# Causal attention followed by a product-key expert layer over sixteen batches

A Trainium2 kernel in raw Bass, and a series of changes to it. Each change is traced through the code, then its result is given.

The kernel software-pipelines 16 batches: a prologue starts batches 0 to 2, and each `iteration(i, ...)` scores the experts of batch i, forms the attention probabilities of batch i + 1, takes the score maxima of batch i + 2, projects batch i + 3 and finishes batch i - 1. `schedule` runs iteration 0, a hardware loop over 1 to 12, and four peeled iterations. PE does all matmuls and transposes into eight PSUM banks: three two-bank tensors `score[0]` to `score[2]`, whose last one also carries the attention scores as `att`, and two one-bank tensors `misc[0]` and `misc[1]`. ScalarE copies PSUM out and takes the exponentials, VectorE selects and masks, GpSimd does elementwise work, and the sync engine moves data. Only hand-written semaphores order the engines; `at` and `every` turn a batch number into the count to wait for.

## The inputs

The reference program's inputs, by name, type and shape:

~~~text
L0_attn_x: float32 [16, 256, 128]
L0_attn_w_attn: float32 [128, 144]
L0_attn_w_proj: float32 [128, 128]
L0_ffn_gamma: float32 [128]
L0_ffn_wq: float32 [1024, 128]
L0_ffn_keys: float32 [8, 32, 2, 64]
L0_ffn_table_down: float32 [8192, 128]
L0_ffn_table_up: float32 [8192, 128]
~~~

## The kernel

This version passes the check below. Parts that the changes do not touch are left out, as marked.

~~~python
import concourse.bass as bass
from concourse import mybir
from contextlib import ExitStack
FP32 = mybir.dt.float32
BF16 = mybir.dt.bfloat16
FP16 = mybir.dt.float16
ALU = mybir.AluOpType
ACT = mybir.ActivationFunctionType
AX = mybir.AxisListType
P = 128
BATCHES, T, D = 16, 256, 128
TILES = T // P
H, HD = 16, 8
FH, KEYS, DK = 8, 32, 64
EXPERTS = KEYS * KEYS
CH = EXPERTS // P
TOPK = 16
LISTS = 2 * FH
LN_EPS = 1e-5
MASKED = -float(2 ** 100)
LOWEST = -3.0e38
SIM_PEAK = float(2 ** 15)
Q_PIECE = (0, 0, 0, 1, 1, 2)
K_PIECE = (0, 1, 2, 0, 1, 0)
STACK = len(Q_PIECE) * HD
PAIR_BLOCKS = ((0, 1, 16), (1, 1, 8), (2, 2, 5), (4, 4, 3), (8, 8, 1))
PAIRS = sum(na * nb for _, na, nb in PAIR_BLOCKS)
BANK = 512
MAX_STEPS = 12
BUFS = 3
def later(batch):
    return not isinstance(batch, int) or batch > 0
def held(eng, value):
    return value if isinstance(value, int) else eng.to_reg(value)
def build(nc, x, w_attn, w_proj, gamma, wq, keys, down, up, consts, out):
    ctx = ExitStack()
    with ctx:
        def sb(name, shape, dt=FP32):
            return ctx.enter_context(nc.sbuf_tensor(name, shape, dt))
        raised = {}
        def signal(name, per_batch=1):
            sem = ctx.enter_context(nc.semaphore(name))
            raised[sem] = per_batch
            return sem
        def at(sem, batch, n):
            return batch * raised[sem] + n
        def every(sem, batch):
            return at(sem, batch, raised[sem])
        q_scratch = nc.dram_tensor("q_scratch", (P, 3, T), BF16, kind="Internal").ap()
        SEL = P + 2 * BANK + T
# ... lines 51 to 121 left out
        acc = sb("acc", [P, TILES, EXPERTS])
        act_t = sb("act_t", [P, CH, T])
        gated_t = sb("gated_t", [P, CH, T])
        fin = sb("fin", [P, TILES, D])
        consts_f, wqs, keyt, wkey_sq, all_ones = [
            prob[:, :, :].rearrange("p a b -> p (a b)")[0:rows, end - width:end] for rows, width, end in (
                (P, SEL + EXPERTS, SEL + EXPERTS), (DK, LISTS * D, 6 * EXPERTS), (DK, LISTS * KEYS, 13 * BANK),
                (P, LISTS * KEYS, 14 * BANK), (P, P, 15 * BANK))]
        score = [ctx.enter_context(nc.psum_tensor(f"score{n}", [P, EXPERTS], FP32)) for n in range(BUFS)]
        att = [score[2][:, n * BANK:(n + 1) * BANK] for n in range(2)]
        misc = [ctx.enter_context(nc.psum_tensor(f"misc{n}", [P, BANK], FP32)) for n in range(2)]
        weights_in = signal("weights_in")
        wa_in = signal("wa_in")
        ident_in = signal("ident_in")
        consts_in = signal("consts_in")
        ones_in = signal("ones_in")
        setup_pool = signal("setup_pool", 5)
        setup_dve = signal("setup_dve")
        wkey_made = signal("wkey_made")
# ... lines 141 to 189 left out
        KEY_STEPS = 3 * LISTS
        PAIR_STEPS = len(PAIR_BLOCKS) + 1 + 3 * FH + 1
# ... lines 192 to 211 left out
        def schedule(eng, prologue, iteration):
            prologue()
            iteration(0, d=False, f=True, a=True, m=True, p=True)
            with eng.Fori(1, BATCHES - 3) as i:
                iteration(i, d=True, f=True, a=True, m=True, p=True)
            iteration(BATCHES - 3, d=True, f=True, a=True, m=True, p=False)
            iteration(BATCHES - 2, d=True, f=True, a=True, m=False, p=False)
            iteration(BATCHES - 1, d=True, f=True, a=False, m=False, p=False)
            iteration(BATCHES, d=True, f=False, a=False, m=False, p=False)
        @block.sync
        def _(eng):
            x_v = x.rearrange("b (j p) d -> b p j d", p=P)
            out_v = out.rearrange("b (j p) d -> b p j d", p=P)
            def load_x(b):
                value = held(eng, at(xhat_made, b, 0))
                if later(b):
                    eng.wait_ge(setup_dve, 1)
                    eng.wait_ge(xhat_made, value)
                eng.dma_start(xin[:, :, :], x_v[b]).then_inc(x_in, 16)
# ... lines 231 to 246 left out
            def look_ahead(b):
# ... lines 248 to 251 left out
                for c in range(len(K_PIECE)):
                    eng.dma_start(k_ahead[c * HD:(c + 1) * HD, :],
                                  qk_piece[D - 2 * HD:D - HD, K_PIECE[c], T:2 * T]).then_inc(ahead_in, 16)
                eng.wait_ge(scratch_in, stored)
                view = q_scratch.rearrange("(h d) s t -> s d h t", d=HD)
                for c in range(len(Q_PIECE)):
                    eng.dma_start(q_ahead[c * HD:(c + 1) * HD, :, :], view[Q_PIECE[c]]).then_inc(ahead_in, 16)
            def stack_pieces(b):
                used = held(eng, at(att_scores, b, 0))
# ... lines 261 to 263 left out
                for c in range(len(K_PIECE)):
                    eng.dma_start(k_stack[c * HD:(c + 1) * HD, :],
                                  qk_piece[D - 2 * HD:D - HD, K_PIECE[c], T:2 * T]).then_inc(stack_in, 16)
                eng.wait_ge(scratch_in, stored)
                view = q_scratch.rearrange("(h d) s t -> s d h t", d=HD)
                for c in range(len(Q_PIECE)):
                    eng.dma_start(q_stack[c * HD:(c + 1) * HD, :, :], view[Q_PIECE[c]]).then_inc(stack_in, 16)
            def place_max_row(b):
                value = held(eng, every(max_t_made, b))
                used = held(eng, at(att_scores, b, 0))
                eng.wait_ge(max_t_made, value)
                if later(b):
                    eng.wait_ge(att_scores, used)
                row = q_stack[STACK:STACK + 1, :, :].rearrange("o h (j t) -> o (h j) t", t=P)
                eng.dma_start(row, max_t[:, :]).then_inc(max_row_in, 16)
            def store(b):
                value = held(eng, every(fin_made, b))
                eng.wait_ge(setup_dve, 1)
                eng.wait_ge(fin_made, value)
                eng.dma_start(out_v[b], fin[:, :, :]).then_inc(out_stored, 16)
            def prologue():
                load_x(0)
                eng.dma_start(ident[:, :], consts[:, 0:P]).then_inc(ident_in, 16)
                eng.dma_start(wa[:, :], w_attn).then_inc(wa_in, 16)
                eng.dma_start(consts_f, consts).then_inc(consts_in, 16)
                load_x(1)
                for dst, src in ((wp[:, :], w_proj), (gam[:, :], gamma), (wqs[:, :], wq.rearrange("k l d -> k (l d)")),
                                 (keyt[:, :], keys), (wdt[:, :], down),
                                 (wu[:, :, :], up.rearrange("(c p) d -> p c d", p=P))):
                    eng.dma_start(dst, src).then_inc(weights_in, 16)
                eng.wait_ge(setup_dve, 3)
                eng.dma_start(k_stack[STACK:STACK + 1, :], ones_row).then_inc(ones_in, 16)
                store_pieces(0)
                look_ahead(0)
                stack_pieces(0)
                load_residual(0)
                load_x(2)
                store_pieces(1)
                look_ahead(1)
                place_max_row(0)
                stack_pieces(1)
                store_pieces(2)
                look_ahead(2)
                place_max_row(1)
            def iteration(i, d, f, a, m, p):
                if a:
                    load_residual(i + 1)
                if p:
                    load_x(i + 3)
                if m:
                    stack_pieces(i + 2)
                    place_max_row(i + 2)
                if p:
                    store_pieces(i + 3)
                    look_ahead(i + 3)
                if d:
                    store(i - 1)
# ... lines 321 to 323 left out
        def _(eng):
# ... lines 325 to 365 left out
            def add_head(b, j, h):
                eng.wait_ge(prob_masked, at(prob_masked, b, j * FH + h + 1))
                if h == 1:
                    if later(b):
# ... lines 370 to 375 left out
            def prologue():
                eng.memset(half_neg[:, :], -0.5).then_inc(setup_pool, 1)
                eng.memset(v_blocks[:, :, :], 0.0).then_inc(setup_pool, 1)
                eng.memset(one_blocks[:, :], 0.0).then_inc(setup_pool, 1)
                eng.memset(all_ones[:, :], 1.0).then_inc(setup_pool, 1)
                eng.wait_ge(setup_pool, 4)
                eng.memset(one_blocks[:, :].rearrange("p (m w) -> p m w", m=4)[:, :, 0:HD],
                           1.0).then_inc(setup_pool, 1)
                make_xhat(0)
                make_xhat(1)
                qk_low_piece(0)
                qk_low_piece(1)
                make_xhat(2)
                eng.wait_ge(unit_step, 3)
                eng.tensor_tensor(unit_inv[:, :], unit[:, :], half_neg[:, 0:1], ALU.pow).then_inc(unit_step, 1)
                make_xn(0)
                sim_low_piece(0, 0)
                sim_low_piece(0, 1)
                qk_low_piece(2)
            def iteration(i, d, f, a, m, p):
                if a:
                    make_xn(i + 1)
                if p:
                    make_xhat(i + 3)
                if a:
                    sim_low_piece(i + 1, 0)
                    sim_low_piece(i + 1, 1)
                if f:
                    add_head(i, 0, 1)
                    add_head(i, 0, 2)
                    add_head(i, 0, 3)
                if p:
                    qk_low_piece(i + 3)
                if f:
                    for h in range(4, FH):
                        add_head(i, 0, h)
                if f and a:
                    for h in range(1, FH):
                        add_head(i, 1, h)
            schedule(eng, prologue, iteration)
        @block.scalar
        def _(eng):
            def xhat_back(b):
                eng.wait_ge(xhat_tp, every(xhat_tp, b))
                if later(b):
                    eng.wait_ge(v_made, at(v_made, b, 0))
                eng.activation(xhat_t[:, :], misc[0][:, 0:T], ACT.Copy).then_inc(xhat_t_made, 1)
            def qk_high_piece(b):
                eng.wait_ge(qk_made, every(qk_made, b))
                if later(b):
                    eng.wait_ge(stack_in, at(stack_in, b, 0))
                    eng.wait_ge(ahead_in, at(ahead_in, b, 0))
                    eng.wait_ge(scratch_in, at(scratch_in, b, 0))
                eng.activation(qk_piece[:, 0, :], misc[1][:, :], ACT.Copy).then_inc(qk_high, 1)
            def qk_middle_piece(b):
                eng.wait_ge(qk_rest_made, every(qk_rest_made, b))
                eng.activation(qk_piece[:, 1, :], qk_rest[:, :], ACT.Copy).then_inc(qk_middle, 1)
            def v_back(b):
                eng.wait_ge(v_made, every(v_made, b))
                if later(b):
                    eng.wait_ge(v_copied, at(v_copied, b, 0))
                eng.activation(v_next[:, :, :], misc[0][:, 0:TILES * HD].rearrange("p (j e) -> p j e", e=HD),
                               ACT.Copy).then_inc(v_next_made, 1)
            def copy_v(b):
                if later(b):
                    eng.wait_ge(av_made, at(av_made, b, 0))
                else:
                    eng.wait_ge(setup_pool, 5)
                eng.wait_ge(v_next_made, every(v_next_made, b))
                eng.activation(v_blocks[:, :, :].rearrange("p j (m w) -> p j m w", m=4)[:, :, :, 0:HD],
                               v_next[:, :, :].unsqueeze(2).broadcast_to([P, TILES, 4, HD]),
                               ACT.Copy).then_inc(v_copied, 1)
            def max_scores_back(b, u):
                eng.wait_ge(max_scores, at(max_scores, b, u + 1))
                if u == 0 and later(b):
                    eng.wait_ge(max_step, at(max_step, b, 0))
                if u < 4:
                    dst = halves[0][:, 4 * u:4 * u + 4, 0, :]
                    src = att[u % 2][:, :].rearrange("p (h k) -> p h k", h=4)
                else:
                    dst = late_scores[:, 2 * (u - 4):2 * (u - 3), :].rearrange("p h k -> p (h k)")
                    src = att[u % 2][:, :]
                eng.activation(dst, src, ACT.Copy).then_inc(max_kept, 1)
            def max_back(b):
                eng.wait_ge(max_tp, every(max_tp, b))
                if later(b):
                    eng.wait_ge(max_row_in, at(max_row_in, b, 0))
                eng.activation(max_t[:, :], misc[0][0:H * TILES, 0:P], ACT.Copy).then_inc(max_t_made, 1)
            def att_exp(b, u):
                if u == 0 and later(b):
                    eng.wait_ge(av_made, at(av_made, b, 0))
                eng.wait_ge(att_scores, at(att_scores, b, u + 1))
                if u < 8:
                    dst = probs0[:, 2 * u:2 * u + 2, :].rearrange("p h t -> p (h t)")
                else:
                    dst = probs1[:, 4 * (u - 8):4 * (u - 7), :].rearrange("p h t -> p (h t)")
                eng.activation(dst, att[u % 2][:, :], ACT.Exp, scale=float(HD) ** -0.5).then_inc(att_probs, 1)
            def age_x2(b):
                eng.wait_ge(x2_copied, every(x2_copied, b))
                if later(b):
                    eng.wait_ge(fin_made, at(fin_made, b, 0))
                eng.activation(x2_aged[:, :, :], x2_kept[:, :, :], ACT.Copy).then_inc(x2_moved, 1)
            def copy_x2(b):
                eng.wait_ge(x2_made, every(x2_made, b))
                if later(b):
                    eng.wait_ge(x2_moved, at(x2_moved, b, 0))
                eng.activation(x2_kept[:, :, :], x2[:, :, :], ACT.Copy).then_inc(x2_copied, 1)
            def xn_back(b):
                eng.wait_ge(xn_tp, every(xn_tp, b))
                if later(b):
                    eng.wait_ge(hidden, at(hidden, b, 0))
                    eng.wait_ge(sim_made, at(sim_made, b, 0))
                eng.activation(xn_t[:, :], misc[0][:, 0:T], ACT.Copy).then_inc(xn_t_made, 1)
            def sim_back(b, j):
                eng.wait_ge(sim_made, at(sim_made, b, j + 1))
                if later(b):
                    eng.wait_ge(key_step, at(key_step, b, 0))
                    eng.wait_ge(sim_low, at(sim_low, b, 0))
                eng.activation(sim[:, j, :], misc[1 - j][:, :], ACT.Copy).then_inc(sim_kept, 1)
            def sim_high_piece(b, j):
                eng.wait_ge(sim_kept, at(sim_kept, b, j + 1))
# ... lines 497 to 500 left out
            def pieces_back(b, j):
# ... lines 502 to 504 left out
                eng.activation(pieces_t[:, j, :, :].rearrange("p h t -> p (h t)"),
                               misc[j][:, :].bitcast(FP16), ACT.Copy).then_inc(piece_t_made, 1)
            def activate(b, j):
                if j == 0:
# ... lines 509 to 516 left out
            def best_exp(b, j):
# ... lines 518 to 520 left out
                eng.activation(exps[:, j, :, :].rearrange("p h k -> p (h k)"),
                               shifted[:, j, :, :].rearrange("p h k -> p (h k)"), ACT.Exp,
                               scale=unit[:, :]).then_inc(exps_made, 1)
            def log_sum(b, j):
                eng.wait_ge(total_made, at(total_made, b, j + 1))
                eng.activation(log_total[:, j, :], total[:, j, :], ACT.Ln).then_inc(log_made, 1)
            def pair_probs(b, j, h):
# ... lines 528 to 536 left out
                eng.activation(prob[:, g, :], score[g % BUFS][:, :], ACT.Exp, bias=neg_lse[:, j, h:h + 1],
                               scale=unit[:, :]).then_inc(prob_made, 1)
            def prologue():
                eng.preload_act_table_set("natural_log_exp_and_others")
                xhat_back(0)
                qk_high_piece(0)
                v_back(0)
                copy_v(0)
                qk_middle_piece(0)
                xhat_back(1)
                for u in range(MAX_STEPS):
                    max_scores_back(0, u)
                qk_high_piece(1)
                v_back(1)
                qk_middle_piece(1)
                max_back(0)
                for u in range(MAX_STEPS):
                    att_exp(0, u)
                xhat_back(2)
                for u in range(MAX_STEPS):
                    max_scores_back(1, u)
                xn_back(0)
                sim_back(0, 0)
                sim_back(0, 1)
                sim_high_piece(0, 0)
                sim_high_piece(0, 1)
                copy_v(1)
                qk_high_piece(2)
                v_back(2)
                qk_middle_piece(2)
                max_back(1)
# ... lines 568 to 632 left out
        def _(eng):
# ... lines 634 to 654 left out
            def fold_max(b, first, last):
                if first == 0:
                    eng.wait_ge(max_kept, every(max_kept, b))
                    eng.tensor_tensor(halves[0][:, :, 1, :], late_scores[:, :, 0:P], late_scores[:, :, P:T],
                                      ALU.max).then_inc(max_step, 1)
# ... lines 660 to 670 left out
                eng.tensor_reduce(neg_max[:, :, :], halves[4][:, :, :, :], AX.X, ALU.max,
                                  negate=True).then_inc(max_step, 1)
            def make_y(b):
                if later(b):
                    eng.wait_ge(proj_made, at(proj_made, b, 0))
                eng.wait_ge(av_made, every(av_made, b))
                eng.reciprocal(y_t[:, :], misc[0][:, T:2 * T]).then_inc(y_inverse, 1)
                eng.wait_ge(y_inverse, every(y_inverse, b))
                eng.tensor_tensor(y_t[:, :], misc[0][:, 0:T], y_t[:, :], ALU.mult).then_inc(y_t_made, 1)
            def make_x2(b):
                eng.wait_ge(proj_made, every(proj_made, b))
# ... lines 682 to 686 left out
                eng.tensor_tensor(x2[:, :, :].rearrange("p j d -> p (j d)"),
                                  xres[:, :, :].rearrange("p j d -> p (j d)"),
                                  misc[1][:, 0:TILES * D], ALU.add).then_inc(x2_made, 1)
                eng.wait_ge(x2_made, every(x2_made, b))
                if later(b):
# ... lines 692 to 725 left out
            def select_pairs(b, j):
# ... lines 727 to 729 left out
                for a0, na, nb in PAIR_BLOCKS:
                    dst = cand[:, :, col:col + na * nb].rearrange("p h (a b) -> p h a b", b=nb)
                    xs = top[:, j, 0:LISTS:2, a0:a0 + na].unsqueeze(3).broadcast_to([P, FH, na, nb])
                    ys = top[:, j, 1:LISTS:2, 0:nb].unsqueeze(2).broadcast_to([P, FH, na, nb])
                    eng.tensor_tensor(dst, xs, ys, ALU.add).then_inc(pair_step, 1)
                    col += na * nb
                ends = top[:, j, :, 0:TOPK:TOPK - 1].rearrange("p (h a) e -> p h a e", a=2)
                eng.tensor_reduce(size[:, j, :], ends, AX.XY, ALU.add,
                                  apply_absolute_value=True).then_inc(pair_step, 1)
                n += len(PAIR_BLOCKS)
                value = held(eng, at(pair_step, b, n))
# ... lines 741 to 766 left out
            def sum_best(b, j):
                eng.wait_ge(exps_made, at(exps_made, b, j + 1))
                eng.tensor_reduce(total[:, j, :], exps[:, j, :, :], AX.X, ALU.add).then_inc(total_made, 1)
# ... lines 770 to 775 left out
            def mask(b, j, h):
# ... lines 777 to 780 left out
                eng.scalar_tensor_tensor(prob[:, g, :], score[g % BUFS][:, :], cut[:, j, h:h + 1], prob[:, g, :],
                                         ALU.is_ge, ALU.mult).then_inc(prob_masked, 1)
            def add_late_head(h):
                g = FH + h
                eng.wait_ge(prob_masked, at(prob_masked, BATCHES - 1, g + 1))
                if h == 1:
                    eng.wait_ge(acc_tp, at(acc_tp, BATCHES - 1, 0))
# ... lines 788 to 799 left out
            def finish(b):
# ... lines 801 to 809 left out
                eng.tensor_tensor(fin[:, :, :].rearrange("p j d -> p (j d)"),
                                  residual[:, :, :].rearrange("p j d -> p (j d)"),
                                  misc[1][:, 0:TILES * D], ALU.add).then_inc(fin_made, 1)
            def prologue():
                ln1(0)
                eng.wait_ge(consts_in, 16)
                eng.tensor_copy(cb[:, :], consts_f[:, 0:SEL]).then_inc(setup_dve, 1)
                eng.tensor_copy(ident_h[:, :], consts_f[:, 0:P]).then_inc(setup_dve, 1)
                eng.tensor_copy(sel[:, :], consts_f[:, SEL:SEL + EXPERTS]).then_inc(setup_dve, 1)
                qk_remainder(0)
                ln1(1)
                qk_remainder(1)
                fold_max(0, 0, 6)
                ln1(2)
                eng.wait_ge(wkey_made, 1)
                eng.tensor_scalar(wkey[:, :], score[0][:, BANK:2 * BANK], gam[:, 0:1], None,
                                  ALU.mult).then_inc(wkey_read, 1)
                eng.wait_ge(wkey_read, 1)
                eng.tensor_tensor(wkey_sq[:, :], wkey[:, :], wkey[:, :], ALU.mult).then_inc(unit_step, 1)
                eng.wait_ge(weights_in, 6 * 16)
                eng.tensor_scalar(wdt[:, :], wdt[:, :], gam[:, 0:1], None, ALU.mult).then_inc(setup_done, 1)
                eng.wait_ge(norms_made, 1)
                eng.tensor_reduce(unit[:, :], score[0][:, 0:BANK], AX.X, ALU.max).then_inc(unit_step, 1)
                eng.wait_ge(unit_step, 2)
                eng.tensor_scalar(unit[:, :], unit[:, :], 1e-30, D / SIM_PEAK ** 2, ALU.max,
                                  ALU.mult).then_inc(unit_step, 1)
                eng.wait_ge(unit_step, 4)
                eng.tensor_scalar(wkey[:, :], wkey[:, :], unit_inv[:, :], None, ALU.mult).then_inc(setup_done, 1)
                eng.reciprocal(unit[:, :], unit_inv[:, :]).then_inc(unit_step, 1)
                eng.wait_ge(unit_step, 5)
                eng.tensor_scalar(neg_unit[:, :], unit[:, :], -1.0, None, ALU.mult).then_inc(unit_step, 1)
                make_y(0)
                make_x2(0)
                fold_max(1, 0, 6)
                qk_remainder(2)
            def iteration(i, d, f, a, m, p):
                if f:
                    select_keys(i, 0)
                if d:
                    gate(i - 1, 0)
                if f:
                    select_keys(i, 1)
                    select_pairs(i, 0)
                if a:
                    make_y(i + 1)
                if d:
                    gate(i - 1, 1)
                if a:
                    make_x2(i + 1)
                if f:
                    select_pairs(i, 1)
                    sum_best(i, 0)
                if p:
                    ln1(i + 3)
                if f:
                    log_sum_exp(i, 0)
                if m:
                    fold_max(i + 2, 0, 6)
                if f:
                    sum_best(i, 1)
                    for h in range(4):
                        mask(i, 0, h)
                    log_sum_exp(i, 1)
                    mask(i, 0, 4)
                    mask(i, 0, 5)
                if p:
                    qk_remainder(i + 3)
                if f:
                    mask(i, 0, 6)
                    mask(i, 0, 7)
                    mask(i, 1, 0)
                    if not a:
                        mask(i, 1, 1)
                        add_late_head(1)
                    for h in range(1 if a else 2, FH):
                        mask(i, 1, h)
                        if not a:
                            add_late_head(h)
                        if d and h == 4:
                            finish(i - 1)
                elif d:
                    finish(i - 1)
            schedule(eng, prologue, iteration)
        @block.tensor
        def _(eng):
            def fold_keys():
                eng.wait_ge(weights_in, 6 * 16)
                for l in range(LISTS):
                    ins = eng.matmul(score[0][:, BANK + l * KEYS:BANK + (l + 1) * KEYS], wqs[:, l * D:(l + 1) * D],
                                     keyt[:, l * KEYS:(l + 1) * KEYS], start=True, stop=True)
                ins.then_inc(wkey_made, 1)
            def two_transposes(bank, src, sig):
                for j in range(TILES):
                    ins = eng.transpose(bank[:, j * P:(j + 1) * P], src[:, j, :], ident[:, :])
                ins.then_inc(sig, 1)
            def xhat_transpose(b, reader, of_batch):
                eng.wait_ge(xhat_made, every(xhat_made, b))
                eng.wait_ge(reader, every(reader, of_batch))
                two_transposes(misc[0], xhat, xhat_tp)
            def project_qkv(b, reader, of_batch):
                eng.wait_ge(xhat_t_made, every(xhat_t_made, b))
                eng.wait_ge(reader, every(reader, of_batch))
                eng.matmul(misc[1][:, 0:T], wa[:, 0:D], xhat_t[:, :], start=True, stop=True)
                eng.matmul(misc[1][:, T:2 * T], wa[:, 2 * HD:D + 2 * HD], xhat_t[:, :],
                           start=True, stop=True).then_inc(qk_made, 1)
                for j in range(TILES):
                    ins = eng.matmul(misc[0][:, j * HD:(j + 1) * HD], xhat_t[:, j * P:(j + 1) * P],
                                     wa[:, D + HD:D + 2 * HD], start=True, stop=True)
                ins.then_inc(v_made, 1)
            def scores_for_max(b, u):
                if u == 0:
                    if later(b):
                        eng.wait_ge(att_probs, at(att_probs, b, 0))
                    eng.wait_ge(ahead_in, every(ahead_in, b))
                elif u > 1:
                    eng.wait_ge(max_kept, at(max_kept, b, u - 1))
                bank = att[u % 2]
                nh, nk, h0, j = (4, P, 4 * u, 0) if u < 4 else (2, T, 2 * (u - 4), 1)
                for n in range(nh):
                    eng.matmul(bank[:, n * nk:(n + 1) * nk], q_ahead[:, h0 + n, j * P:(j + 1) * P],
                               k_ahead[:, 0:nk], start=n == 0, stop=False)
                late = bank[:, :].rearrange("p (n k) -> p n k", k=nk)[:, :, nk - P:nk]
                ins = eng.matmul(late, ident_bf, mask_q[:, 0:nh, :], start=False, stop=True)
                ins.then_inc(max_scores, 1)
            def max_transpose(b, reader, of_batch):
                eng.wait_ge(max_step, every(max_step, b))
                eng.wait_ge(reader, every(reader, of_batch))
                eng.transpose(misc[0][0:H * TILES, 0:P], neg_max[:, :, :].rearrange("p h j -> p (h j)"),
                              ident[:, :]).then_inc(max_tp, 1)
            def scores_for_probs(b, u):
                if u == 0:
                    eng.wait_ge(stack_in, every(stack_in, b))
                    eng.wait_ge(max_row_in, every(max_row_in, b))
                    if not later(b):
                        eng.wait_ge(ones_in, 16)
                    if isinstance(b, int) and b < 2:
                        eng.wait_ge(max_kept, every(max_kept, b))
                    else:
                        eng.wait_ge(prob_masked, at(prob_masked, b - 2, TILES * FH - 1))
                elif u > 1:
                    eng.wait_ge(att_probs, at(att_probs, b, u - 1))
                bank = att[u % 2]
                if u < 8:
                    nq, k, q = T, k_stack[:, 0:P], q_stack[:, 2 * u:2 * u + 2, :]
                else:
                    nq, k, q = P, k_stack[:, P:T], q_stack[:, 4 * (u - 8):4 * (u - 7), P:T]
                eng.matmul(bank[:, :], k, q, start=True, stop=False)
                early = bank[:, :].rearrange("p (n t) -> p n t", t=nq)[:, :, 0:P]
                eng.matmul(early, ident_bf, mask_t[:, 0:BANK // nq, :], start=False, stop=True).then_inc(att_scores, 1)
            def weigh_values(b, j, reader, of_batch):
                if j == 0:
                    eng.wait_ge(v_copied, every(v_copied, b))
                    eng.wait_ge(reader, every(reader, of_batch))
                    eng.wait_ge(att_probs, at(att_probs, b, 8))
                else:
                    eng.wait_ge(att_probs, every(att_probs, b))
                for m in range(4):
                    for n in range(2):
                        for g in range(4):
                            block = (one_blocks[:, :] if n else v_blocks[:, j, :])[:, 32 * m:32 * m + 32]
                            rows = misc[0][32 * g:32 * g + 32, n * T:(n + 1) * T]
                            if j == 0:
                                eng.matmul(rows, block, probs0[:, 4 * g + m, :], start=m + n == 0, stop=False)
                            else:
                                ins = eng.matmul(rows[:, P:T], block, probs1[:, 4 * g + m, :], start=False,
                                                 stop=m + n == 4)
                if j == 1:
                    ins.then_inc(av_made, 1)
            def project_y(b, reader, of_batch):
                eng.wait_ge(y_t_made, every(y_t_made, b))
                eng.wait_ge(reader, every(reader, of_batch))
                for j in range(TILES):
                    ins = eng.matmul(misc[1][:, j * D:(j + 1) * D], y_t[:, j * P:(j + 1) * P], wp[:, :],
                                     start=True, stop=True)
                ins.then_inc(proj_made, 1)
            def xn_transpose(b, reader, of_batch):
                eng.wait_ge(xn_made, every(xn_made, b))
                eng.wait_ge(reader, every(reader, of_batch))
                two_transposes(misc[0], xn, xn_tp)
            def key_scores(b, j, reader, of_batch):
                eng.wait_ge(reader, every(reader, of_batch))
                eng.wait_ge(xn_t_made, every(xn_t_made, b))
                eng.matmul(misc[1 - j][:, :], xn_t[:, j * P:(j + 1) * P], wkey[:, :],
                           start=True, stop=True).then_inc(sim_made, 1)
            def hidden_units(b, j):
                if later(b):
                    eng.wait_ge(gated, at(gated, b - 1, j + 1))
                for c in range(CH):
                    ins = eng.matmul(score[j][:, c * P:(c + 1) * P], wdt[:, c * P:(c + 1) * P],
                                     xn_t[:, j * P:(j + 1) * P], start=True, stop=True)
                ins.then_inc(hidden, 1)
            def piece_transposes(b, j, reader, of_batch):
                eng.wait_ge(sim_kept, every(sim_kept, b))
                eng.wait_ge(reader, every(reader, of_batch))
                eng.wait_ge(sim_low, at(sim_low, b, j + 1))
                dst = misc[j][:, :].bitcast(FP16)
                for h in range(FH):
                    ins = eng.transpose(dst[:, h * P:(h + 1) * P],
                                        pieces[:, j, h, :, :].rearrange("p s k -> p (s k)"), ident_h[:, :])
                ins.then_inc(piece_tp, 1)
            def pair_scores(b, j, h, a, m):
                g = j * FH + h
                if h == 0:
                    eng.wait_ge(piece_t_made, at(piece_t_made, b, j + 1))
                if g < 2:
                    eng.wait_ge(act_made, at(act_made, b, g + 1))
                elif g == 2 and m:
                    eng.wait_ge(max_kept, every(max_kept, b + 2))
                elif g == 2 and a:
                    eng.wait_ge(att_probs, every(att_probs, b + 1))
                elif g == 2:
                    eng.wait_ge(prob_masked, at(prob_masked, b - 1, TILES * FH - 1))
                else:
                    eng.wait_ge(prob_masked, at(prob_masked, b, g - 2))
                for half in range(2):
                    cols = slice(half * BANK, (half + 1) * BANK)
                    ins = eng.matmul(score[g % BUFS][:, cols], pieces_t[:, j, h, :], sel[:, cols],
                                     start=True, stop=True)
                ins.then_inc(scores_made, 1)
            def acc_transposes(b, j):
                eng.wait_ge(prob_masked, every(prob_masked, b))
                if j == 1 and isinstance(b, int) and b == BATCHES - 1:
                    eng.wait_ge(late_added, FH - 1)
                else:
                    eng.wait_ge(acc_added, at(acc_added, b, (FH - 1) * (j + 1)))
                for c in range(CH):
                    ins = eng.transpose(score[j][:, c * P:(c + 1) * P], acc[:, j, c * P:(c + 1) * P], ident[:, :])
                ins.then_inc(acc_tp, 1)
            def expert_output(b, j, chunks, reader, of_batch):
                if j == 0 and chunks[0] == 0:
                    eng.wait_ge(reader, every(reader, of_batch))
                eng.wait_ge(gated, at(gated, b, j + 1))
                for c in chunks:
                    ins = eng.matmul(misc[1][:, j * D:(j + 1) * D], gated_t[:, c, j * P:(j + 1) * P],
                                     wu[:, c, :], start=c == 0, stop=c == CH - 1)
                if chunks[-1] == CH - 1:
                    ins.then_inc(down_made, 1)
            def prologue():
                eng.wait_ge(ident_in, 16)
                xhat_transpose(0, setup_pool, 0)
                eng.wait_ge(wa_in, 16)
                project_qkv(0, xhat_t_made, 0)
                xhat_transpose(1, v_next_made, 0)
                eng.wait_ge(setup_dve, 3)
                for u in range(MAX_STEPS):
                    scores_for_max(0, u)
                project_qkv(1, qk_rest_made, 0)
                fold_keys()
                max_transpose(0, v_next_made, 1)
                eng.wait_ge(unit_step, 1)
                eng.matmul(score[0][:, 0:BANK], all_ones[:, :], wkey_sq[:, :], start=True,
                           stop=True).then_inc(norms_made, 1)
                for u in range(MAX_STEPS):
                    scores_for_probs(0, u)
                xhat_transpose(2, max_t_made, 0)
                weigh_values(0, 0, xhat_t_made, 2)
                weigh_values(0, 1, xhat_t_made, 2)
                for u in range(4):
                    scores_for_max(1, u)
                project_y(0, qk_rest_made, 1)
                eng.wait_ge(setup_done, 2)
                for u in range(4, MAX_STEPS):
                    scores_for_max(1, u)
                xn_transpose(0, y_t_made, 0)
                key_scores(0, 0, x2_made, 0)
                key_scores(0, 1, xn_t_made, 0)
                eng.wait_ge(sim_kept, every(sim_kept, 0))
                project_qkv(2, v_copied, 1)
                max_transpose(1, v_next_made, 2)
            def iteration(i, d, f, a, m, p):
                if a:
                    for u in range(6):
                        scores_for_probs(i + 1, u)
                if d:
                    acc_transposes(i - 1, 0)
                if a:
                    for u in range(6, 8):
                        scores_for_probs(i + 1, u)
                if f:
                    if isinstance(i, int) and i == BATCHES - 1:
                        piece_transposes(i, 0, sim_kept, i)
                    else:
                        piece_transposes(i, 0, max_t_made, i + 1)
                if a:
                    for u in range(8, 10):
                        scores_for_probs(i + 1, u)
                if f:
                    if isinstance(i, int) and i < 2:
                        piece_transposes(i, 1, qk_rest_made, i + 2)
                    else:
                        piece_transposes(i, 1, fin_made, i - 2)
                if a:
                    for u in range(10, MAX_STEPS):
                        scores_for_probs(i + 1, u)
                if m:
                    for u in range(6):
                        scores_for_max(i + 2, u)
                if a:
                    weigh_values(i + 1, 0, piece_t_made, i)
                    weigh_values(i + 1, 1, piece_t_made, i)
                if m:
                    for u in range(6, MAX_STEPS):
                        scores_for_max(i + 2, u)
                if d:
                    acc_transposes(i - 1, 1)
                if f:
                    hidden_units(i, 0)
                if a:
                    project_y(i + 1, piece_t_made, i)
                if f:
                    hidden_units(i, 1)
                if a:
                    xn_transpose(i + 1, y_t_made, i + 1)
                if f:
# ... lines 1124 to 1131 left out
                    xhat_transpose(i + 3, sim_kept, i + 1)
                if f:
                    pair_scores(i, 0, 3, a, m)
                    pair_scores(i, 0, 4, a, m)
                if p:
                    project_qkv(i + 3, sim_kept, i + 1)
                if f:
                    for h in range(5, FH):
                        pair_scores(i, 0, h, a, m)
                if m:
                    if p:
                        max_transpose(i + 2, v_next_made, i + 3)
                    else:
                        max_transpose(i + 2, sim_kept, i + 1)
                if d:
                    if p:
                        reader, of_batch = qk_rest_made, i + 3
                    elif a:
                        reader, of_batch = sim_kept, i + 1
                    elif f:
                        reader, of_batch = piece_t_made, i
                    else:
                        reader, of_batch = fin_made, i - 2
                for n in range(4):
                    if f:
                        pair_scores(i, 1, n, a, m)
                    if d:
                        expert_output(i - 1, n // 2, range(4 * (n % 2), 4 * (n % 2) + 4), reader, of_batch)
                if f:
                    for h in range(4, FH):
                        pair_scores(i, 1, h, a, m)
            schedule(eng, prologue, iteration)
def constants():
    import numpy as np
    eye = np.eye(P, dtype=np.float32)
    q, k = np.arange(P)[:, None], np.arange(P)[None, :]
    tri = np.where(k > q, np.float32(MASKED), np.float32(0))
    masks = [np.tile(tri, (1, 4)), np.tile(tri.T, (1, 4))]
    pair = np.arange(EXPERTS)
    spread = np.concatenate([(np.arange(KEYS)[:, None] == pair // KEYS),
                             (np.arange(KEYS)[:, None] == pair % KEYS)]).astype(np.float32)
    return np.hstack([eye] + masks + [np.ones((P, T), np.float32), np.vstack([spread, spread])])
def kernel(L0_attn_x, L0_attn_w_attn, L0_attn_w_proj, L0_ffn_gamma, L0_ffn_wq, L0_ffn_keys,
# ... lines 1175 to 1191 left out
    args = [nc.dram_tensor(n, a.shape, mybir.dt.from_np(a.dtype), kind="ExternalInput").ap()
            for n, a in arrays.items()]
    out = nc.dram_tensor("out", (BATCHES, T, D), FP32, kind="ExternalOutput").ap()
# ... lines 1195 to 1198 left out
~~~

## The check

Each version is built for the chip and then run in the instruction-level simulator with its race detector on. The run must end, and the outputs must be finite and agree with the reference within bounds. A version can fail by a data race (a PSUM bank conflict among them), a semaphore race, a deadlock, NaN or inf, wrong values, a read of memory that it has not written, or a refusal by the build. The simulator fills memory that was never written with NaN and refuses most reads of bytes that still belong to an earlier tile.

## Change 1, to the kernel above

This one passes the check and is taken as given; a later change starts from it.

~~~diff
--- before.py
+++ after.py
@@ -1044,6 +1044,9 @@
                                      wu[:, c, :], start=c == 0, stop=c == CH - 1)
                 if chunks[-1] == CH - 1:
                     ins.then_inc(down_made, 1)
+            def keep_busy(bank, count):
+                for _ in range(count):
+                    eng.matmul(bank[:, 0:T], ident_h[:, :], sel[:, 0:T], start=True, stop=True)
             def prologue():
                 eng.wait_ge(ident_in, 16)
                 xhat_transpose(0, setup_pool, 0)
@@ -1051,11 +1054,13 @@
                 project_qkv(0, xhat_t_made, 0)
                 xhat_transpose(1, v_next_made, 0)
                 eng.wait_ge(setup_dve, 3)
+                keep_busy(score[1], 40)
                 for u in range(MAX_STEPS):
                     scores_for_max(0, u)
                 project_qkv(1, qk_rest_made, 0)
                 fold_keys()
                 max_transpose(0, v_next_made, 1)
+                keep_busy(score[1], 16)
                 eng.wait_ge(unit_step, 1)
                 eng.matmul(score[0][:, 0:BANK], all_ones[:, :], wkey_sq[:, :], start=True,
                            stop=True).then_inc(norms_made, 1)
@@ -1078,8 +1083,10 @@
                 max_transpose(1, v_next_made, 2)
             def iteration(i, d, f, a, m, p):
                 if a:
+                    eng.wait_ge(max_t_made, every(max_t_made, i + 1))
                     for u in range(6):
                         scores_for_probs(i + 1, u)
+                        keep_busy(misc[0], 2)
                 if d:
                     acc_transposes(i - 1, 0)
                 if a:
@@ -1157,9 +1164,13 @@
                         pair_scores(i, 1, n, a, m)
                     if d:
                         expert_output(i - 1, n // 2, range(4 * (n % 2), 4 * (n % 2) + 4), reader, of_batch)
+                if m:
+                    eng.wait_ge(max_t_made, every(max_t_made, i + 2))
                 if f:
                     for h in range(4, FH):
                         pair_scores(i, 1, h, a, m)
+                        if m:
+                            keep_busy(misc[0], 4)
             schedule(eng, prologue, iteration)
 def constants():
     import numpy as np
~~~

## Change 2, to the kernel above

~~~diff
--- before.py
+++ after.py
@@ -1044,6 +1044,9 @@
                                      wu[:, c, :], start=c == 0, stop=c == CH - 1)
                 if chunks[-1] == CH - 1:
                     ins.then_inc(down_made, 1)
+            def keep_busy(count):
+                for _ in range(count):
+                    eng.matmul(misc[0][:, T:2 * T], ident_h[:, :], sel[:, 0:T], start=True, stop=True)
             def prologue():
                 eng.wait_ge(ident_in, 16)
                 xhat_transpose(0, setup_pool, 0)
@@ -1051,6 +1054,7 @@
                 project_qkv(0, xhat_t_made, 0)
                 xhat_transpose(1, v_next_made, 0)
                 eng.wait_ge(setup_dve, 3)
+                keep_busy(40)
                 for u in range(MAX_STEPS):
                     scores_for_max(0, u)
                 project_qkv(1, qk_rest_made, 0)
@@ -1138,6 +1142,8 @@
                 if f:
                     for h in range(5, FH):
                         pair_scores(i, 0, h, a, m)
+                        if p:
+                            keep_busy(4)
                 if m:
                     if p:
                         max_transpose(i + 2, v_next_made, i + 3)
~~~

The change adds `keep_busy`, which issues dummy matmuls into columns `T:2 * T` of `misc[0]`, 40 in the prologue and four after each late `pair_scores(i, 0, h, a, m)`. Two things are to be checked: whether `xhat_back(1)` is never reading the `misc[0]` bank while the prologue's `keep_busy(40)` writes it, and whether `v_back(i + 3)` is never reading that bank while the loop's `keep_busy(4)` writes it.

`xhat_transpose(1, v_next_made, 0)` writes `misc[0][:, 0:256]` and raises `xhat_tp` to 2. ScalarE's `xhat_back(1)` waits for that 2 and for `v_made` at 1, then reads `misc[0][:, 0:T]`. PE's next lines are `eng.wait_ge(setup_dve, 3)` and `keep_busy(40)`. The three `setup_dve` increments come from VectorE copies that stand ahead of `ln1(1)`, so they tell PE nothing about `xhat_back(1)`.

The 40 matmuls write columns 256 to 511. `misc[0]` is `[P, BANK]` in FP32, 512 x 4 = 2048 bytes, so these columns share one bank with the transposed data. The PSUM page of the Trainium skill states that two engines on one bank and quadrant collide even at disjoint columns. PE first waits for `xhat_t_made` at 2 inside `project_qkv(1, qk_rest_made, 0)`, behind the 40 matmuls. The ScalarE read and the PE writes are unordered on all 128 partitions.

The loop's `keep_busy(4)` stands in `iteration`, which PE enters after its whole prologue, so the first place decides.

Verdict: it fails with a data race.

Result: the version failed with a data race.

~~~text
PsumBankConflict: PSUM bank conflict (core 0): Activation READ(misc0) and the earlier PE WRITE(misc0) both use PSUM bank 6, partitions 0-31, and nothing orders them: the earlier instruction is PE instruction #28 and engine Activation is only synchronized with PE instructions through #8. Two engines may not access one 2048-byte PSUM bank within the same 32-partition quadrant at the same time, reads included and whether or not their bytes overlap (here partitions 0-127 on PE and 0-127 on Activation): the bank is one single-ported RAM per partition and the hardware does not arbitrate. On trn2 the NEFF runs to completion and NRT reports TRAINIUM_NC_ERROR_TYPE_PSUM_COLLISION (NRT_EXEC_COMPLETED_WITH_ERR, code 1004), a colliding read can return corrupted data and a colliding Activation or DVE write is mostly dropped; measured for every pairing of a PE write, an Activation read or write and a DVE read or write in one block, clean across quadrants and across banks. Order the two with a semaphore wait, or put them on different banks. (neuron-cc's scheduler fences such pairs, in a pass concourse does not run; Tile serializes the accesses to each PSUM bank.)
[cut]
~~~

## Change 3, to the kernel above

This one passes the check and is taken as given; some later changes start from it.

~~~diff
--- before.py
+++ after.py
@@ -27,6 +27,7 @@
 PAIRS = sum(na * nb for _, na, nb in PAIR_BLOCKS)
 BANK = 512
 MAX_STEPS = 12
+ATT_BANKS = 4
 BUFS = 3
 def later(batch):
     return not isinstance(batch, int) or batch > 0
@@ -128,7 +129,7 @@
                 (P, SEL + EXPERTS, SEL + EXPERTS), (DK, LISTS * D, 6 * EXPERTS), (DK, LISTS * KEYS, 13 * BANK),
                 (P, LISTS * KEYS, 14 * BANK), (P, P, 15 * BANK))]
         score = [ctx.enter_context(nc.psum_tensor(f"score{n}", [P, EXPERTS], FP32)) for n in range(BUFS)]
-        att = [score[2][:, n * BANK:(n + 1) * BANK] for n in range(2)]
+        att = [score[2 - n // 2][:, (n % 2) * BANK:(n % 2 + 1) * BANK] for n in range(ATT_BANKS)]
         misc = [ctx.enter_context(nc.psum_tensor(f"misc{n}", [P, BANK], FP32)) for n in range(2)]
         weights_in = signal("weights_in")
         wa_in = signal("wa_in")
@@ -451,10 +452,10 @@
                     eng.wait_ge(max_step, at(max_step, b, 0))
                 if u < 4:
                     dst = halves[0][:, 4 * u:4 * u + 4, 0, :]
-                    src = att[u % 2][:, :].rearrange("p (h k) -> p h k", h=4)
+                    src = att[u % ATT_BANKS][:, :].rearrange("p (h k) -> p h k", h=4)
                 else:
                     dst = late_scores[:, 2 * (u - 4):2 * (u - 3), :].rearrange("p h k -> p (h k)")
-                    src = att[u % 2][:, :]
+                    src = att[u % ATT_BANKS][:, :]
                 eng.activation(dst, src, ACT.Copy).then_inc(max_kept, 1)
             def max_back(b):
                 eng.wait_ge(max_tp, every(max_tp, b))
@@ -469,7 +470,7 @@
                     dst = probs0[:, 2 * u:2 * u + 2, :].rearrange("p h t -> p (h t)")
                 else:
                     dst = probs1[:, 4 * (u - 8):4 * (u - 7), :].rearrange("p h t -> p (h t)")
-                eng.activation(dst, att[u % 2][:, :], ACT.Exp, scale=float(HD) ** -0.5).then_inc(att_probs, 1)
+                eng.activation(dst, att[u % ATT_BANKS][:, :], ACT.Exp, scale=float(HD) ** -0.5).then_inc(att_probs, 1)
             def age_x2(b):
                 eng.wait_ge(x2_copied, every(x2_copied, b))
                 if later(b):
@@ -918,12 +919,12 @@
                 ins.then_inc(v_made, 1)
             def scores_for_max(b, u):
                 if u == 0:
-                    if later(b):
-                        eng.wait_ge(att_probs, at(att_probs, b, 0))
                     eng.wait_ge(ahead_in, every(ahead_in, b))
-                elif u > 1:
-                    eng.wait_ge(max_kept, at(max_kept, b, u - 1))
-                bank = att[u % 2]
+                if u >= ATT_BANKS:
+                    eng.wait_ge(max_kept, at(max_kept, b, u - ATT_BANKS + 1))
+                elif later(b):
+                    eng.wait_ge(att_probs, at(att_probs, b - 1, MAX_STEPS - ATT_BANKS + u + 1))
+                bank = att[u % ATT_BANKS]
                 nh, nk, h0, j = (4, P, 4 * u, 0) if u < 4 else (2, T, 2 * (u - 4), 1)
                 for n in range(nh):
                     eng.matmul(bank[:, n * nk:(n + 1) * nk], q_ahead[:, h0 + n, j * P:(j + 1) * P],
@@ -946,9 +947,9 @@
                         eng.wait_ge(max_kept, every(max_kept, b))
                     else:
                         eng.wait_ge(prob_masked, at(prob_masked, b - 2, TILES * FH - 1))
-                elif u > 1:
-                    eng.wait_ge(att_probs, at(att_probs, b, u - 1))
-                bank = att[u % 2]
+                elif u >= ATT_BANKS:
+                    eng.wait_ge(att_probs, at(att_probs, b, u - ATT_BANKS + 1))
+                bank = att[u % ATT_BANKS]
                 if u < 8:
                     nq, k, q = T, k_stack[:, 0:P], q_stack[:, 2 * u:2 * u + 2, :]
                 else:
@@ -994,6 +995,8 @@
             def hidden_units(b, j):
                 if later(b):
                     eng.wait_ge(gated, at(gated, b - 1, j + 1))
+                else:
+                    eng.wait_ge(max_kept, every(max_kept, b + 2))
                 for c in range(CH):
                     ins = eng.matmul(score[j][:, c * P:(c + 1) * P], wdt[:, c * P:(c + 1) * P],
                                      xn_t[:, j * P:(j + 1) * P], start=True, stop=True)
@@ -1026,7 +1029,9 @@
                     ins = eng.matmul(score[g % BUFS][:, cols], pieces_t[:, j, h, :], sel[:, cols],
                                      start=True, stop=True)
                 ins.then_inc(scores_made, 1)
-            def acc_transposes(b, j):
+            def acc_transposes(b, j, reader, of_batch):
+                if j == 1:
+                    eng.wait_ge(reader, every(reader, of_batch))
                 eng.wait_ge(prob_masked, every(prob_masked, b))
                 if j == 1 and isinstance(b, int) and b == BATCHES - 1:
                     eng.wait_ge(late_added, FH - 1)
@@ -1081,7 +1086,7 @@
                     for u in range(6):
                         scores_for_probs(i + 1, u)
                 if d:
-                    acc_transposes(i - 1, 0)
+                    acc_transposes(i - 1, 0, prob_masked, i - 1)
                 if a:
                     for u in range(6, 8):
                         scores_for_probs(i + 1, u)
@@ -1111,7 +1116,12 @@
                     for u in range(6, MAX_STEPS):
                         scores_for_max(i + 2, u)
                 if d:
-                    acc_transposes(i - 1, 1)
+                    if m:
+                        acc_transposes(i - 1, 1, max_kept, i + 2)
+                    elif a:
+                        acc_transposes(i - 1, 1, att_probs, i + 1)
+                    else:
+                        acc_transposes(i - 1, 1, prob_masked, i - 1)
                 if f:
                     hidden_units(i, 0)
                 if a:
~~~

## Change 4, on top of change 3

~~~diff
--- before.py
+++ after.py
@@ -452,10 +452,10 @@
                     eng.wait_ge(max_step, at(max_step, b, 0))
                 if u < 4:
                     dst = halves[0][:, 4 * u:4 * u + 4, 0, :]
-                    src = att[u % ATT_BANKS][:, :].rearrange("p (h k) -> p h k", h=4)
+                    src = att[u % 2][:, :].rearrange("p (h k) -> p h k", h=4)
                 else:
                     dst = late_scores[:, 2 * (u - 4):2 * (u - 3), :].rearrange("p h k -> p (h k)")
-                    src = att[u % ATT_BANKS][:, :]
+                    src = att[u % 2][:, :]
                 eng.activation(dst, src, ACT.Copy).then_inc(max_kept, 1)
             def max_back(b):
                 eng.wait_ge(max_tp, every(max_tp, b))
~~~

The change makes `max_scores_back` index its source as `att[u % 2]` instead of `att[u % ATT_BANKS]`. Two things are to be checked: whether at every step `u` `max_scores_back` reads the bank that `scores_for_max` wrote for that step, and whether the `max_scores` and `max_kept` waits keep PE from writing a bank while ScalarE reads it.

`scores_for_max(0, u)` writes `att[u % ATT_BANKS]`: steps 0 and 1 fill the halves of `score[2]`, steps 2 and 3 those of `score[1]`. `max_scores_back(0, u)` now reads `att[u % 2]`. Steps 0 and 1 match. Step 2 put heads 8 to 11 into `att[2]`, but the read goes to `att[0]`, which was written for heads 0 to 3. The first place fails at steps 2, 3, 6, 7, 10 and 11.

PE's step 4 writes `att[0]` again behind `eng.wait_ge(max_kept, at(max_kept, b, u - ATT_BANKS + 1))`, a count of 1, so only ScalarE's step 0 must be complete. ScalarE's step 2 waits for `max_scores` 3, which PE's step 2 raises. Once `max_kept` is 1, PE writes step 4 into `att[0]` while ScalarE passes through step 1 and reads `att[0]` for step 2. Nothing orders the two, and the PSUM page of the Trainium skill makes one bank shared by two engines at once a collision. Step 1 is safe, since PE's step 5 waits for 2. The misread heads act only downstream of this read, so the race is met first.

Verdict: it fails with a data race.

Result: the version failed with a data race.

~~~text
PsumBankConflict: PSUM bank conflict (core 0): Activation READ(score2) and the earlier PE WRITE(score2) both use PSUM bank 4, partitions 0-31, and nothing orders them: the earlier instruction is PE instruction #30 and engine Activation is only synchronized with PE instructions through #23. Two engines may not access one 2048-byte PSUM bank within the same 32-partition quadrant at the same time, reads included and whether or not their bytes overlap (here partitions 0-127 on PE and 0-127 on Activation): the bank is one single-ported RAM per partition and the hardware does not arbitrate. On trn2 the NEFF runs to completion and NRT reports TRAINIUM_NC_ERROR_TYPE_PSUM_COLLISION (NRT_EXEC_COMPLETED_WITH_ERR, code 1004), a colliding read can return corrupted data and a colliding Activation or DVE write is mostly dropped; measured for every pairing of a PE write, an Activation read or write and a DVE read or write in one block, clean across quadrants and across banks. Order the two with a semaphore wait, or put them on different banks. (neuron-cc's scheduler fences such pairs, in a pass concourse does not run; Tile serializes the accesses to each PSUM bank.)
[cut]
~~~

## Change 5, on top of change 3

~~~diff
--- before.py
+++ after.py
@@ -470,7 +470,7 @@
                     dst = probs0[:, 2 * u:2 * u + 2, :].rearrange("p h t -> p (h t)")
                 else:
                     dst = probs1[:, 4 * (u - 8):4 * (u - 7), :].rearrange("p h t -> p (h t)")
-                eng.activation(dst, att[u % ATT_BANKS][:, :], ACT.Exp, scale=float(HD) ** -0.5).then_inc(att_probs, 1)
+                eng.activation(dst, att[u % 2][:, :], ACT.Exp, scale=float(HD) ** -0.5).then_inc(att_probs, 1)
             def age_x2(b):
                 eng.wait_ge(x2_copied, every(x2_copied, b))
                 if later(b):
~~~

The change makes `att_exp` index its source as `att[u % 2]` instead of `att[u % ATT_BANKS]`. Two things are to be checked: whether at every step `u` `att_exp` reads the bank that `scores_for_probs` wrote for that step, and whether the `att_scores` and `att_probs` waits keep PE from writing a bank while ScalarE reads it.

`scores_for_probs(0, u)` puts heads 2u and 2u + 1 into `att[u % ATT_BANKS]` for u < 8, so step 2 leaves heads 4 and 5 in `att[2]`, the first half of `score[1]`. `att_exp(0, 2)` fills `probs0[:, 4:6, :]` from `att[2 % 2]`, which is `att[0]`, the first half of `score[2]`, written at step 0 for heads 0 and 1. Bank and step disagree wherever u % 4 is 2 or 3.

The write that follows in `att[0]` is PE's step 4, behind `eng.wait_ge(att_probs, at(att_probs, b, u - ATT_BANKS + 1))`, a count of 1. That count is reached when `att_exp(0, 0)` completes. `att_exp(0, 2)` itself waits only for `att_scores` 3, raised by PE's step 2. So after the first exponential PE is free to write heads 8 and 9 into `att[0]`, and ScalarE, two steps further, reads that same bank with no wait between them. By the PSUM page of the Trainium skill this is a bank collision.

Probabilities from the wrong heads are a second fault, but they appear only in the final comparison; the unordered read in the prologue comes first.

Verdict: it fails with a data race.

Result: the version failed with a data race.

~~~text
PsumBankConflict: PSUM bank conflict (core 0): Activation READ(score2) and the earlier PE WRITE(score2) both use PSUM bank 4, partitions 0-31, and nothing orders them: the earlier instruction is PE instruction #83 and engine Activation is only synchronized with PE instructions through #80. Two engines may not access one 2048-byte PSUM bank within the same 32-partition quadrant at the same time, reads included and whether or not their bytes overlap (here partitions 0-127 on PE and 0-127 on Activation): the bank is one single-ported RAM per partition and the hardware does not arbitrate. On trn2 the NEFF runs to completion and NRT reports TRAINIUM_NC_ERROR_TYPE_PSUM_COLLISION (NRT_EXEC_COMPLETED_WITH_ERR, code 1004), a colliding read can return corrupted data and a colliding Activation or DVE write is mostly dropped; measured for every pairing of a PE write, an Activation read or write and a DVE read or write in one block, clean across quadrants and across banks. Order the two with a semaphore wait, or put them on different banks. (neuron-cc's scheduler fences such pairs, in a pass concourse does not run; Tile serializes the accesses to each PSUM bank.)
[cut]
~~~

## Change 6, on top of change 1

~~~diff
--- before.py
+++ after.py
@@ -1083,10 +1083,8 @@
                 max_transpose(1, v_next_made, 2)
             def iteration(i, d, f, a, m, p):
                 if a:
-                    eng.wait_ge(max_t_made, every(max_t_made, i + 1))
                     for u in range(6):
                         scores_for_probs(i + 1, u)
-                        keep_busy(misc[0], 2)
                 if d:
                     acc_transposes(i - 1, 0)
                 if a:
~~~

The change removes the wait on `max_t_made` and the `keep_busy(misc[0], 2)` calls around the first six `scores_for_probs` of an iteration. Two things are to be checked: whether the first write to `misc[0]` in the iteration still follows the read by `max_back(i + 1)`, and whether `scores_for_probs(i + 1, u)` still starts only after that batch's max row is in `q_stack`.

The last matmul into `misc[0]` that ScalarE reads before iteration i is `max_transpose` for batch i + 1, read by `max_back(i + 1)`, which raises `max_t_made`. With the dummy matmuls gone, PE's iteration starts with `scores_for_probs`, which writes `score[2]`, and `acc_transposes(i - 1, 0)`, which writes `score[0]`. The first write to `misc[0]` is `piece_transposes(i, 0, max_t_made, i + 1)`, and its line `eng.wait_ge(reader, every(reader, of_batch))` is the very count removed above it. In iteration 15 `a` is false, so the removed lines never ran there. The write still follows the read.

`scores_for_probs(i + 1, 0)` waits for `every(max_row_in, b)`. That count comes from the DMA in `place_max_row`, issued on the sync engine only after `eng.wait_ge(max_t_made, value)`, and its 16 increments mean the row has landed in `q_stack`. `place_max_row` of the next batch waits for all `att_scores` of this one, so two rows never mix in the count. Steps 1 to 5 follow step 0 on PE. The removed matmuls carried no `then_inc`, so no count changes.

Verdict: it passes the check.

Result: the version passed the check.
